# A change to a kernel

A Trainium2 kernel in raw Bass. Each change is traced through the code before it is run; then its result is given, and at the end why.

## The inputs

The reference program's inputs, by name, type and shape:

~~~text
x: float32 [2, 64, 64, 128]
L0_conv_w_qkv: float32 [128, 384]
L0_conv_b_qkv: float32 [384]
L0_conv_rpb: float32 [4, 13, 13]
L0_conv_w_proj: float32 [128, 128]
L0_conv_b_proj: float32 [128]
L1_attn_W: float32 [384, 128]
L1_attn_b: float32 [384]
L1_ffn_W: float32 [128, 128]
L1_ffn_V: float32 [128, 128]
L1_ffn_gamma: float32 [128]
L1_ffn_beta: float32 [128]
~~~

## The kernel

This version passes the check below. Parts that the changes do not touch are left out, as marked.

~~~python
import concourse.bass as bass
from concourse import mybir
from contextlib import ExitStack
def neighborhood_attention_linear_attention_rnn_kernel(
    nc: bass.Bass,
    x: bass.AP,
    w_qkv: bass.AP,
    b_qkv: bass.AP,
    rpb: bass.AP,
    w_proj: bass.AP,
    b_proj: bass.AP,
    attn_w: bass.AP,
# ... lines 13 to 22 left out
):
# ... lines 24 to 29 left out
    B, H, W, C = 2, 64, 64, 128
    NH, K = 4, 7
    HD = C // NH
    SCALE = HD ** -0.5
    PAD = K // 2
    HP, WP = H + 2 * PAD, W + 2 * PAD
    T = H * W
    NT = B * T // 128
    QR, QC = 4, 8
    Q = QR * QC
    KR, KC = QR + K - 1, QC + K - 1
    KEYS = KR * KC
    MAIN = 124
    REST = 20
    FIRST = KEYS - REST
    NEW = MAIN - FIRST
    NB = W // QC
    GBL = 128 // Q
    SB = H // QR
    ST = QR * W // 128
    HC = HD + 1
    VC = NH * HC
    GN_EPS, LN_EPS, BN_EPS, DEN_EPS = 1e-5, 1e-5, 1e-5, 1e-6
    G = 512
# ... lines 54 to 56 left out
    TG = G // 128
# ... lines 58 to 69 left out
    def wait(e, s, value):
        if not isinstance(value, int) or value > 0:
            e.wait_ge(s, value)
    with ExitStack() as whole:
# ... lines 74 to 77 left out
        def sem(name):
            return whole.enter_context(nc.semaphore(name))
        v_windows = nc.dram_tensor("v_windows", (B, NB + 2, HP, KC * VC), f32, kind="Internal").ap()
        t_map = nc.dram_tensor("t_map", (B * T, C), f32, kind="Internal").ap()
        rpb_pad = nc.dram_tensor("rpb_pad", (NH, 2 * K - 1, KC + QC - 1), f32, kind="Internal").ap()
        sb = tensors(whole)
        res = sb("res", [128, NT, C])
        ident = sb("ident", [128, 128])
# ... lines 86 to 113 left out
        def layernorm_vector(dve, norm, part):
# ... lines 115 to 122 left out
            nc.vector.tensor_tensor(diff, diff, diff, ALU.mult).then_inc(step, 1)
            nc.vector.tensor_scalar(var, var, 1.0 / C, LN_EPS, ALU.mult, ALU.add).then_inc(step, 1)
            nc.vector.tensor_scalar(mean, mean, 0.5, None, ALU.mult).then_inc(step, 1)
            dve.wait_ge(step, before + 6)
            nc.vector.scalar_tensor_tensor(out=var, in0=diff, scalar=0.25, in1=var,
                                           op0=ALU.mult, op1=ALU.add).then_inc(step, 1)
            dve.wait_ge(ln_root[norm], part + 1)
            nc.vector.reciprocal(rstd, std).then_inc(step, 1)
            dve.wait_ge(step, before + 8)
            nc.vector.scalar_tensor_tensor(out=ln_diff[:, t], in0=mean, scalar=-1.0, in1=rstd,
                                           op0=ALU.mult, op1=ALU.mult).then_inc(step, 1)
        def layernorm_scalar(act, norm, part):
            t = (EARLY, LATE)[part]
            act.wait_ge(ln_step[norm], part * LN_STEPS + 7)
            nc.scalar.activation(ln_std[:, t], ln_var[:, t], ACT.Sqrt).then_inc(ln_root[norm], 1)
        with ExitStack() as layer0:
            sb = tensors(layer0)
            q_map = sb("q_map", [128, NB, B * H, QC])
            k_map = sb("k_map", [128, B, HP, WP])
# ... lines 142 to 148 stand in the diff
            v_stored = [[sem(f"v_stored{b}{i}") for i in range(4)] for b in range(B)]
            v_border_set = sem("v_border_set")
            v_cleared = sem("v_cleared")
            bp_in = sem("bp_in")
            wp_in = sem("wp_in")
            def store_values(sp, g):
                b, s, r = g // GB, g % VT, PAD + g % GB * GR
                for src, j, c, n in ((v_tok[0::2, s, :, :], 1, PAD, TG),
                                     (v_tok[1::2, s, :, :], 1, PAD + TG, TG),
                                     (v_tok[1::2, s, TG - PAD:TG, :], 2, 0, PAD),
                                     (v_tok[0::2, s, 0:PAD, :], 0, KC - PAD, PAD)):
                    to = v_windows[b, j, r, :]
                    sp.dma_start(bass.AP(to.tensor, to.offset + c * VC,
                                         [[KC * VC, GR], [HP * KC * VC, NB], [1, n * VC]]),
                                 src.rearrange("p t c -> p (t c)")).then_inc(v_stored[b][s], 16)
            with ExitStack() as stage:
# ... lines 165 to 183 left out
                toeplitz = sb("toeplitz", [128, NH, KEYS])
# ... lines 185 to 214 left out
                GN_STEPS = 10
                FOLDS = 4
                with nc.Block() as block:
                    @block.sync
                    def _(sp):
                        sp.dma_start(ident[:], identity).then_inc(ident_in, 16)
                        for g in range(NG):
                            sp.dma_start(res[:, g * TG:(g + 1) * TG, :], x_tok[:, g * TG:(g + 1) * TG, :])\
                                .then_inc(x_in[g], 16)
                        sp.wait_ge(zero_set, 1)
                        n = PAD * VC
                        for b in range(B):
                            for r in (0, HP - PAD):
                                edge = v_windows[b, 1, r, :]
                                sp.dma_start(bass.AP(edge.tensor, edge.offset,
                                                     [[HP * KC * VC, NB], [n, KC], [1, n]]),
                                             zeros[0:NB * KC, :]).then_inc(v_border_set, 16)
                            for j, c in ((1, 0), (NB, KC - PAD)):
                                sp.dma_start(v_windows[b, j, PAD:PAD + H, c * VC:(c + PAD) * VC], zeros[0:H, :])\
                                    .then_inc(v_border_set, 16)
                        sp.dma_start(bias_tab[:, :, :, 0, :], window_mask).then_inc(mask_in, 16)
                        sp.dma_start(weights1[:, 0:3, :], attn_w.rearrange("(m p) c -> p m c", p=128))\
                            .then_inc(weights1_in, 16)
                        sp.dma_start(weights1[:, 3, :], ffn_w).then_inc(weights1_in, 16)
                        sp.dma_start(weights1[:, 4, :], ffn_v).then_inc(weights1_in, 16)
                        sp.dma_start(attn_bqk[:, 0:1], column(attn_b[0:C])).then_inc(weights1_in, 16)
                        sp.dma_start(attn_bqk[:, 1:2], column(attn_b[C:2 * C])).then_inc(weights1_in, 16)
                        sp.dma_start(attn_bv[:], row(attn_b[2 * C:3 * C]).partition_broadcast(128))\
                            .then_inc(weights1_in, 16)
                        sp.dma_start(tri[:], causal).then_inc(weights1_in, 16)
                        sp.dma_start(gamma_c[:], column(gamma)).then_inc(weights1_in, 16)
                        sp.dma_start(beta_c[:], column(beta)).then_inc(weights1_in, 16)
                        sp.dma_start(wp[:], w_proj).then_inc(wp_in, 16)
                        for g in range(NG - 1):
                            sp.wait_ge(v_out, g + 1)
                            store_values(sp, g)
                    @block.gpsimd
                    def _(pool):
# ... lines 253 to 260 left out
                        pool.dma_start(rpb_pad.rearrange("h a b -> (h a) b"),
                                       zeros[0:NH * (2 * K - 1), 0:KC + QC - 1]).then_inc(rpb_zeroed, 16)
                        nc.gpsimd.memset(v_tok[:], 1.0).then_inc(ones_set, 1)
                        for b in range(B):
                            for edge in (slice(0, PAD), slice(HP - PAD, HP)):
                                nc.gpsimd.memset(k_map[:, b, edge, :], 0.0).then_inc(k_border_set, 1)
                            for edge in (slice(0, PAD), slice(WP - PAD, WP)):
                                nc.gpsimd.memset(k_map[:, b, PAD:PAD + H, edge], 0.0).then_inc(k_border_set, 1)
                        nc.gpsimd.memset(v_rest[:], 0.0).then_inc(v_cleared, 1)
                        pool.wait_ge(rpb_zeroed, 16)
                        pool.dma_start(rpb_pad[:, :, QC - PAD - 1:QC - PAD - 1 + 2 * K - 1], rpb)\
                            .then_inc(rpb_placed, 16)
                        pool.wait_ge(rpb_placed, 16)
                        for i in range(QR):
                            for j in range(QC):
                                at = i * QC + j
                                pool.dma_start(
                                    toeplitz[at:at + 1, :, :].rearrange("p h (a b) -> p h a b", a=KR),
                                    rpb_pad[:, PAD - i:PAD - i + KR, QC - 1 - j:QC - 1 - j + KC].unsqueeze(0))\
                                    .then_inc(toeplitz_in, 16)
                        pool.wait_ge(toeplitz_in, 16 * Q)
                        for g in range(1, GBL):
                            pool.dma_start(toeplitz[g * Q:(g + 1) * Q], toeplitz[0:Q]).then_inc(toeplitz_spread, 16)
                        pool.wait_ge(mask_in, 16)
                        pool.wait_ge(toeplitz_spread, 16 * (GBL - 1))
                        for r in range(3):
                            for c in range(2):
                                nc.gpsimd.tensor_tensor(bias_tab[:, r, c, 1:NH],
                                                        bias_tab[:, r, c, 0:1].broadcast_to([128, NH - 1, KEYS]),
                                                        toeplitz[:, 1:NH], ALU.add).then_inc(bias_built, 1)
# ... lines 291 to 296 left out
                    def _(pe):
                        def turn(g):
                            pe.wait_ge(x_in[g], 16)
                            if g >= 2:
                                pe.wait_ge(xt_ready, g - 1)
                            to = ps_t[g % 2][:].rearrange("p (i n) -> p n i", i=TG)
                            for i in range(TG):
                                last = nc.tensor.transpose(to[:, i * 128 // TG:(i + 1) * 128 // TG, :],
                                                           res[:, g * TG + i, :], ident[:])
                            last.then_inc(transposed, 1)
# ... lines 307 to 323 left out
                        def project(g):
                            b, s = g // GB, g % 2
                            if g % GB == 0:
                                pe.wait_ge(folded, b * FOLDS + 1)
                            pe.wait_ge(xt_ready, g + 1)
                            cols = x_t[:, g * G:(g + 1) * G]
                            if g > 0:
                                pe.wait_ge(q_out, g)
                            nc.tensor.matmul(in_order(ps_q), wn[:, b, 0:C], cols, start=True, stop=True).then_inc(qk_mm, 1)
                            if g > 0:
                                pe.wait_ge(k_out, g)
                            nc.tensor.matmul(in_order(ps_k), wn[:, b, C:2 * C], cols, start=True, stop=True).then_inc(qk_mm, 1)
                            if g >= 2:
                                pe.wait_ge(v_out, g - 1)
                            for i in range(TG):
                                last = nc.tensor.matmul(ps_v[s][:, i, :], cols[:, i * 128:(i + 1) * 128],
                                                        wn[:, b, 2 * C:3 * C], start=True, stop=True)
                            last.then_inc(v_mm, 1)
                        def turn_weights():
                            pe.wait_ge(weights1_in, 16 * 9)
                            pe.wait_ge(xt_ready, NG)
                            for m in range(5):
                                last = nc.tensor.transpose(ps_t[m // 4][:, m % 4 * 128:(m % 4 + 1) * 128],
                                                           weights1[:, m, :], ident[:])
                            last.then_inc(weights1_turned, 1)
                        pe.wait_ge(ident_in, 16)
                        for g in range(NG):
                            turn(g)
# ... lines 352 to 354 left out
                        for g in range(NG):
                            project(g)
# ... lines 357 to 363 left out
                    def _(act):
# ... lines 365 to 371 left out
                        def queries(g):
# ... lines 373 to 376 left out
                            nc.scalar.activation(q_map[:, :, g * GR:(g + 1) * GR, :].rearrange("p j h c -> p h j c"),
                                                 ps_q[:].rearrange("p (h j c) -> p h j c", j=NB, c=QC), ACT.Identity,
                                                 bias=bqk_n[:, b, 0:1], scale=SCALE).then_inc(q_out, 1)
                        def keys(g):
                            b, r = g // GB, PAD + g % GB * GR
                            act.wait_ge(qk_mm, g * 2 + 2)
                            nc.scalar.activation(k_map[:, b, r:r + GR, PAD:PAD + W],
                                                 ps_k[:].rearrange("p (h w) -> p h w", w=W), ACT.Identity,
                                                 bias=bqk_n[:, b, 1:2]).then_inc(k_out, 1)
                        def copy_weights():
                            act.wait_ge(weights1_turned, 1)
                            nc.scalar.activation(weights1_t[:, 0:4, :].rearrange("p m c -> p (m c)"), ps_t[0][:],
                                                 ACT.Copy)
                            nc.scalar.activation(weights1_t[:, 4, :], ps_t[1][:, 0:128], ACT.Copy)\
# ... lines 391 to 396 left out
                        for g in range(NG):
                            if g == 4:
                                root(1)
                                nc.scalar.preload_act_table(ACT.Exp)
# ... lines 401 to 405 left out
                    def _(dve):
# ... lines 407 to 409 left out
                        def moments_of(b):
                            dve.wait_ge(gn_stats, (b + 1) * GB)
                            at, one = b * GN_STEPS, slice(b, b + 1)
                            nc.vector.bn_aggr(moments[:, b, :], gstats[:, b * GB:(b + 1) * GB, :]
                                              .rearrange("p g s -> p (g s)")).then_inc(gn_step, 1)
                            dve.wait_ge(gn_step, at + 1)
                            nc.vector.tensor_tensor(gsq[:, one], moments[:, b, 0:1], moments[:, b, 0:1], ALU.mult)\
                                .then_inc(gn_step, 1)
                            dve.wait_ge(gn_step, at + 2)
                            nc.vector.tensor_tensor(moments[:, b, 1:2], moments[:, b, 1:2], gsq[:, one], ALU.add)\
                                .then_inc(gn_step, 1)
                        def scales(b):
                            at, one = b * GN_STEPS, slice(b, b + 1)
                            dve.wait_ge(gn_group, b + 1)
                            nc.vector.tensor_copy(group[:, b, :], ps_g[:, 0:2]).then_inc(gn_step, 1)
                            dve.wait_ge(gn_step, at + 4)
                            nc.vector.tensor_tensor(gstd[:, one], group[:, b, 0:1], group[:, b, 0:1], ALU.mult)\
# ... lines 427 to 429 left out
                            dve.wait_ge(gn_step, at + 6)
# ... lines 431 to 434 left out
                            dve.wait_ge(gn_step, at + 8)
                            nc.vector.scalar_tensor_tensor(out=gshift[:, one], in0=group[:, b, 0:1], scalar=-1.0,
                                                           in1=gscale[:, one], op0=ALU.mult, op1=ALU.mult)\
                                .then_inc(gn_step, 1)
                            dve.wait_ge(weights_in, 16 * 5)
                            nc.vector.tensor_scalar(wn[:, b, :], wqkv[:], gscale[:, one], None, ALU.mult)\
                                .then_inc(folded, 1)
                            dve.wait_ge(gn_step, at + 9)
                            nc.vector.tensor_copy(gshift_cols[:, b, :], gshift[:, one].broadcast_to([128, 128]))\
                                .then_inc(gn_step, 1)
                        def biases(b):
# ... lines 446 to 449 left out
                            nc.vector.tensor_scalar(bqk_n[:, b, 0:1], bqk_n[:, b, 0:1], SCALE, None, ALU.mult)\
                                .then_inc(folded, 1)
                        def values(g):
# ... lines 453 to 456 left out
                            nc.vector.tensor_tensor(
                                v_tok[:, s].rearrange("p t (h c) -> p t h c", c=HC)[:, :, :, 0:HD],
                                ps_v[g % 2][:].rearrange("p t (h c) -> p t h c", c=HD),
                                bv_n[:, b, :].rearrange("p (h c) -> p h c", c=HD).unsqueeze(1)
                                .broadcast_to([128, TG, NH, HD]), ALU.add).then_inc(v_out, 1)
# ... lines 462 to 473 left out
                        for g in range(NG):
                            values(g)
                            if g == 2:
                                scales(1)
                            if g == 5:
                                biases(1)
                                dve.wait_ge(folded, 2 * FOLDS)
            with ExitStack() as stage:
                sb = tensors(stage)
                pb = banks(stage)
                STRIPS = B * SB
                SC = 2 * NH
                probs = sb("probs", [128, 2, 2, NH, KEYS])
                probs_rest = sb("probs_rest", [128, 2, 2, NH * REST])
                negmax = sb("negmax", [128, 2, 2, NH])
# ... lines 489 to 494 stand in the diff
                ps_s = [pb(f"ps_s{i}", [128, 512]) for i in range(NH)]
                ps_key = [pb(f"ps_key{i}", [128, NH, 128]) for i in range(2)]
# ... lines 497 to 508 stand in the diff
                inverted = sem("inverted")
                normalised = sem("normalised")
                o_turned = sem("o_turned")
                o_out = sem("o_out")
                v_in = [sem(f"v_in{i}") for i in range(VS)]
                projected = sem("projected")
                added = sem("added")
                bias_added = sem("bias_added")
                measured = sem("measured")
                def out_w(g):
                    return ps_o[:, g * VC:(g + 1) * VC]
                def out_p(i):
                    return ps_s[i][:, OC:OC + C]
# ... lines 522 to 537 stand in the diff
                            b, r, s = n // SB, n % SB, n % VS
                            if n >= VS:
                                sp.wait_ge(weighed, n - VS + 1)
                            win = v_windows[b, 1, r * QR, :]
                            sp.dma_start(v_main[:, s], bass.AP(win.tensor, win.offset,
                                                               [[VC, 128], [HP * KC * VC, NB], [1, VC]]))\
                                .then_inc(v_in[s], 16)
                            for h in range(NH):
                                sp.dma_start(v_rest[h * REST + NEW:(h + 1) * REST, s, :, h * HC:(h + 1) * HC],
# ... lines 547 to 552 stand in the diff
                            if n % SB == 0:
                                for s in range(VT):
                                    sp.wait_ge(v_stored[n // SB][s], 64 * (GB // VT))
                            load_values(n)
                            if n == 0:
# ... lines 558 to 567 stand in the diff
                                    for h in range(NH):
# ... lines 569 to 644 stand in the diff
                            r = n % SB
                            rows = 0 if r == 0 else 2 if r == SB - 1 else 1
                            for g in range(2):
                                for h in range(NH):
                                    nc.vector.tensor_tensor_reduce(
# ... lines 650 to 656 stand in the diff
                        def normalise(m):
                            dve.wait_ge(weighed, m + 1)
                            for g in range(2):
                                nc.vector.reciprocal(
                                    inverse[:, g, :],
# ... lines 662 to 672 stand in the diff
                            for i in range(ST):
                                last = nc.vector.tensor_tensor(res[:, m * ST + i, :], out_p(i), res[:, m * ST + i, :],
                                                               ALU.add)
                            last.then_inc(added, 1)
                        def measure(m):
# ... lines 678 to 683 stand in the diff
                            if n >= 5:
                                residual(n - 5)
                            if n < STRIPS:
                                bias(n)
                            if 1 <= n <= STRIPS:
                                main_out(n - 1)
                            if 2 <= n <= STRIPS + 1:
                                normalise(n - 2)
                            if n >= 5:
                                measure(n - 5)
                            if n == STRIPS + 2:
                                dve.wait_ge(measured, EARLY.stop)
                                layernorm_vector(dve, 0, 0)
                    @block.scalar
# ... lines 698 to 711 stand in the diff
                                .then_inc(rest_out, 1)
                        def strip_out(m):
                            act.wait_ge(o_turned, m + 1)
                            nc.scalar.activation(
# ... lines 716 to 721 stand in the diff
                                exponential(n, 1, range(NH // 2))
                            if 1 <= n <= STRIPS:
                                main_out(n - 1)
                            if n < STRIPS:
                                exponential(n, 1, range(NH // 2, NH))
                            if 1 <= n <= STRIPS:
                                rest(n - 1)
                            if n >= 3:
                                strip_out(n - 3)
                        nc.scalar.preload_act_table(ACT.Sqrt)
                        layernorm_scalar(act, 0, 0)
        with ExitStack() as stage:
            sb = tensors(stage)
            pb = banks(stage)
            z = sb("z", [128, 2, TG, C])
            z_t = sb("z_t", [128, 2, G])
# ... lines 738 to 782 left out
            def steps(e, ahead, step, between=None):
# ... lines 784 to 786 left out
                for b in range(B):
                    if b and between:
                        between()
                    with e.Fori(b * GB // 2 + (b == 0), (b + 1) * GB // 2 - (b == B - 1)) as r:
# ... lines 791 to 798 left out
            with nc.Block() as block:
                @block.gpsimd
                def _(pool):
                    nc.gpsimd.memset(v_one[:], 1.0).then_inc(one_set, 1)
                    pool.wait_ge(one_set, 1)
                    pool.sem_inc(q_ready, 2)
                    def combine(g, s):
                        pool.wait_ge(qk_read, g * 2 + 3)
                        pool.sem_inc(clip_begun, 1)
# ... lines 808 to 810 left out
                        wait(pool, n_made, g)
# ... lines 812 to 818 left out
                def _(pe):
                    pe.sem_inc(n_made, 1)
                    def turn_z(g, s):
                        pe.wait_ge(z_ready, g + 1)
                        for i in range(TG):
                            last = nc.tensor.transpose(ps_z[:, i, :], z[:, s, i, :], ident[:])
                        last.then_inc(z_turned, 1)
# ... lines 826 to 831 left out
                    def make_v(s):
                        for i in range(TG):
                            last = nc.tensor.matmul(ps_v[:, i, :], z_t[:, s, i * 128:(i + 1) * 128], attn_wt[:, 2, :],
                                                    start=True, stop=True)
                        last.then_inc(v_made, 1)
# ... lines 837 to 840 left out
                    def step(g, s):
# ... lines 842 to 847 left out
                        for i in range(TG):
                            t = slice(i * 128, (i + 1) * 128)
                            last = nc.tensor.matmul(ps_w[:, i, :], qk_t[:, s, 1, t], qk_t[:, s, 0, t],
                                                    start=True, stop=True)
                        last.then_inc(w_made, 1)
# ... lines 853 to 856 left out
                        for i in range(TG):
                            last = nc.tensor.transpose(ps_z[:, i, :], qk_t[:, s, 1, i * 128:(i + 1) * 128], ident[:])
                        last.then_inc(k_turned, 1)
# ... lines 860 to 867 left out
                        for i in range(TG):
                            if i == TG - 1 and not is_first(g):
                                pe.wait_ge(res_ready, g * TG - (TG - 2))
                            last = nc.tensor.matmul(kv_bank(i), k_tok[:, s, i, :], v_one[:, s, i, :],
                                                    start=True, stop=True)
                        last.then_inc(kv_made, 1)
                    def outputs(g, s):
# ... lines 875 to 877 left out
                        for i in range(TG):
                            nc.tensor.matmul(n_bank(i), weights[:, s, i, :], v_one[:, s, i, :], start=True, stop=False)
                            last = nc.tensor.matmul(n_bank(i), qk_t[:, s, 0, i * 128:(i + 1) * 128], kv[:, s, i, :],
                                                    start=False, stop=True)
                        last.then_inc(n_made, 1)
# ... lines 883 to 885 left out
                def _(act):
                    act.sem_inc(qk_read, 2)
                    act.sem_inc(k_out2, 1)
                    def normalise(g, s):
                        for i in range(TG):
                            t = g * TG + i
                            last = nc.scalar.activation(z[:, s, i, :], tile(res, t), ACT.Identity,
                                                        bias=z_shift[:, ds(t, 1)], scale=ln_rstd[:, ds(t, 1)])
                        last.then_inc(z_ready, 1)
# ... lines 895 to 898 left out
                    def exponentials(g, s):
                        for m, bank, free in ((0, ps_q, q_ready), (1, ps_k, k_ready)):
                            act.wait_ge(qk_made, g * 2 + (m + 1))
                            act.wait_ge(free, g + 1)
# ... lines 903 to 912 left out
                    def step(g, s):
# ... lines 914 to 916 left out
                        nc.scalar.activation(k_tok[:, s], ps_z[:], ACT.Copy).then_inc(k_out2, 1)
# ... lines 918 to 925 left out
                def _(sp):
                    for g in range(NG):
                        sp.wait_ge(res_ready, g * TG + (TG + 1))
# ... lines 929 to 931 left out
                def _(dve):
                    for i in range(TG):
                        last = nc.vector.tensor_scalar(z[:, 0, i, :], res[:, i, :], ln_mean[:, i:i + 1],
                                                       ln_rstd[:, i:i + 1], ALU.subtract, ALU.mult)
                    last.then_inc(z_ready, 1)
                    layernorm_vector(dve, 0, 1)
                    dve.wait_ge(one_set, 1)
                    dve.sem_inc(w_masked, 1)
                    dve.sem_inc(res_ready, 1)
                    dve.sem_inc(k_ready, 2)
# ... lines 942 to 953 left out
                    def outputs(g):
# ... lines 955 to 963 left out
                        for i in reversed(range(TG)):
                            t = g * TG + i
                            nc.vector.scalar_tensor_tensor(out=tile(res, t), in0=n_bank(i)[:, 0:C],
                                                           scalar=den[:, i:i + 1], in1=tile(res, t),
                                                           op0=ALU.mult, op1=ALU.add).then_inc(res_ready, 1)
# ... lines 969 to 1009 left out
        with ExitStack() as stage:
# ... lines 1011 to 1037 left out
            ps_x = [pb(f"ps4_x{i}", [128, G]) for i in range(2)]
# ... lines 1039 to 1073 left out
            def normalise(e, i, tiles, ready):
# ... lines 1075 to 1077 left out
                for k in tiles:
                    t = i * TG + k
                    last = e.tensor_scalar(z[:, i % 2, k, :], res[:, t, :], ln_mean[:, t:t + 1],
                                           ln_rstd[:, t:t + 1], ALU.subtract, ALU.mult)
                last.then_inc(ready, 1)
            with nc.Block() as block:
                @block.sync
                def _(sp):
                    for b in range(B):
                        sp.wait_ge(t_stored[b], GB * 16)
                        sp.dma_start(chunked[:, b], t_chunks[:, b]).then_inc(chunked_in[b], 16)
                    first = 0
                    for s in ENDS:
                        sp.wait_ge(y_added, 2 + s + 1)
# ... lines 1092 to 1101 left out
                def _(pe):
                    def turn(g, s, pair=0):
                        pe.wait_ge(z_ready_v, g + 1)
                        pe.wait_ge(z_ready_p, g + 1)
                        if s == 0:
                            pe.wait_ge(z_ready_a, pair + 1)
                        pe.wait_ge(z_out, g + 1)
                        for i in range(TG):
                            last = nc.tensor.transpose(ps_a[s][:, i, :], z[:, s, i, :], ident[:])
                        last.then_inc(z_turned, 1)
# ... lines 1112 to 1126 left out
                    nc.tensor.transpose(ps_w, w_scaled[:], ident[:]).then_inc(wn_turned, 1)
# ... lines 1128 to 1131 left out
                    def turn_state(b, s):
                        nc.tensor.transpose(ps_a[s][:, b, :], latest[:, b, s, :], ident[:]).then_inc(y_turned, 1)
# ... lines 1134 to 1158 left out
                    nc.tensor.transpose(ps_1[0:1, 0:128], worst[:], ident[:]).then_inc(gap_turned, 1)
                @block.scalar
                def _(act):
                    act.sem_inc(z_out, 2)
                    def normalise_one(i):
                        t = i * TG + A_TILE
                        nc.scalar.activation(z[:, i % 2, A_TILE, :], res[:, t, :], ACT.Identity,
                                             bias=ln_diff[:, t:t + 1], scale=ln_rstd[:, t:t + 1])\
# ... lines 1167 to 1182 left out
                    nc.scalar.activation(wn_t[:], ps_w, ACT.Copy).then_inc(wn_ready, 1)
                    act.wait_ge(bn_step, 6)
                    act.wait_ge(constants_set, 2)
                    for b in range(B):
                        act.sem_inc(warmed[b], 1)
# ... lines 1188 to 1193 left out
                    for s in range(L):
                        for b in range(B):
                            act.wait_ge(step_made[b], s + 1)
                            nc.scalar.activation(latest[:, b, s % 2, :], ps_r[b][s % 2][:], ACT.Sigmoid,
                                                 bias=bshift[:]).then_inc(step_done[b], 1)
                @block.vector
                def _(dve):
                    dve.sem_inc(wx_read, 2)
                    def statistics(g, s):
                        dve.wait_ge(wx_made, g + 1)
                        nc.vector.bn_stats(tile(bstats, g), ps_x[s][:]).then_inc(wx_read, 1)
# ... lines 1205 to 1221 left out
                    nc.vector.scalar_tensor_tensor(out=bshift[:], in0=bmv[:, 0:1], scalar=bscale[:],
                                                   in1=gamma_c[:], op0=ALU.mult, op1=ALU.mult).then_inc(bn_step, 1)
                    dve.wait_ge(bn_step, 5)
                    nc.vector.tensor_tensor(bshift[:], beta_c[:], bshift[:], ALU.subtract).then_inc(bn_step, 1)
                    dve.sem_inc(y_added, 2)
# ... lines 1227 to 1243 left out
            with nc.Block() as block:
                @block.sync
                def _(sp):
                    sp.wait_ge(y_stored, 16 * len(ENDS))
# ... lines 1248 to 1268 left out
                def _(act):
                    flag = act.alloc_register("act_apart")
                    act.reg_load(flag, apart[0:1, 0:1])
                    with act.If_ne(flag, 0):
                        act.wait_ge(single_start, 1)
                        act.sem_inc(single_done, 1)
# ... lines 1275 to 1284 left out
                        for b in range(B):
                            with act.Fori(0, L) as i:
                                nc.scalar.activation(one_step[:], half(states, i, b), ACT.Copy).then_inc(single_done, 1)
                                act.wait_ge(single_made, i + (T + 1 + b * L))
                                act.wait_ge(y_stored, i * 16 + 16 * (len(ENDS) + b * L))
                                nc.scalar.activation(one_out[:], ps_1[:, 0:128], ACT.Copy).then_inc(single_out, 1)
# ... lines 1291 to 1299 left out
def _window_mask():
# ... lines 1301 to 1303 left out
    def inside(first, n, keys):
        at = first + np.arange(n)
# ... lines 1306 to 1312 left out
    for g in range(groups):
        for a, r in enumerate(rows):
            for half in range(side):
                at = half * groups + g
# ... lines 1317 to 1340 left out
~~~

## The check

Each version is built for the chip and then run in the instruction-level simulator with its race detector on. The run must end, and the outputs must be finite and agree with the reference within bounds. A version can fail by a data race, a semaphore race, a deadlock, NaN or inf, wrong values, a read of memory that it has not written, or a refusal by the build. The simulator fills memory that was never written with NaN and refuses most reads of bytes that still belong to an earlier tile.

## Change 1, to the kernel above

~~~diff
--- before.py
+++ after.py
@@ -142,7 +142,7 @@
             bias_tab = sb("bias_tab", [128, 3, 2, NH, KEYS])
             wp = sb("wp", [128, C])
             bp = sb("bp", [128, C])
-            VS = 3
+            VS = 2
             v_rest = sb("v_rest", [NH * REST, VS, NB, VC])
             VT = 4
             v_tok = sb("v_tok", [128, VT, TG, VC])
@@ -489,6 +489,8 @@
                 main_t = sb("main_t", [128, 2, 2, NH, 128])
                 rest_t = sb("rest_t", [NH * REST, 2, 2, 128])
                 v_main = sb("v_main", [128, VS, NB, VC])
+                q_now = sb("q_now", [128, 2, NB, Q])
+                k_now = sb("k_now", [128, 2, KR, WP])
                 inverse = sb("inverse", [128, 2, NH])
                 o_n = sb("o_n", [128, 2, 2, C])
                 o_t = sb("o_t", [128, 2, QR * W])
@@ -497,12 +499,14 @@
                 ps_x = pb("ps_x", [128, 4, 128])
                 ps_o = pb("ps_o", [128, 512])
                 OC = 2 * KEYS
+                q_placed = sem("q_placed")
+                k_placed = sem("k_placed")
                 scored = sem("scored")
-                biased = sem("biased")
-                exponentiated = sem("exponentiated")
+                biased = [sem(f"biased{i}") for i in range(2)]
+                exponentiated = [sem(f"exponentiated{g}") for g in range(2)]
+                BIASED = 8 * (1 + NH)
                 gathered = sem("gathered")
                 turned = sem("turned")
-                main_out_a = sem("main_out_a")
                 main_out_v = sem("main_out_v")
                 rest_out = sem("rest_out")
                 weighed = sem("weighed")
@@ -522,16 +526,35 @@
                 with nc.Block() as block:
                     @block.gpsimd
                     def _(pool):
+                        def place_queries(n):
+                            nc.gpsimd.tensor_copy(q_now[:, n % 2].rearrange("p j (r c) -> p j r c", r=QR),
+                                                  q_map[:, :, n * QR:(n + 1) * QR, :]).then_inc(q_placed, 1)
+                        def place_keys(n):
+                            b, r = n // SB, n % SB * QR
+                            nc.gpsimd.tensor_copy(k_now[:, n % 2], k_map[:, b, r:r + KR, :]).then_inc(k_placed, 1)
+                        def gather(n, g):
+                            pool.wait_ge(exponentiated[g], n + 4)
+                            last = nc.gpsimd.tensor_copy(probs_rest[:, n % 2, g, :].rearrange("p (h k) -> p h k", h=NH),
+                                                         probs[:, n % 2, g, :, FIRST:KEYS])
+                            if g == 1:
+                                last.then_inc(gathered, 1)
+                        pool.sem_inc(gathered, 3)
+                        for n in range(2):
+                            place_keys(n)
+                            place_queries(n)
                         pool.wait_ge(bp_in, 16)
                         for n in range(STRIPS):
+                            if n + 2 < STRIPS:
+                                pool.wait_ge(scored, n + 1)
+                                place_keys(n + 2)
+                            gather(n, 0)
+                            if n + 2 < STRIPS:
+                                place_queries(n + 2)
+                            gather(n, 1)
                             t = slice(n * ST, (n + 1) * ST)
                             nc.gpsimd.tensor_tensor(res[:, t, :], res[:, t, :],
                                                     bp[:].unsqueeze(1).broadcast_to([128, ST, C]), ALU.add)\
                                 .then_inc(bias_added, 1)
-                            for g in range(2):
-                                pool.wait_ge(exponentiated, n * SC + (g + 1) * NH)
-                                nc.gpsimd.tensor_copy(probs_rest[:, n % 2, g, :].rearrange("p (h k) -> p h k", h=NH),
-                                                      probs[:, n % 2, g, :, FIRST:KEYS]).then_inc(gathered, 1)
                     @block.sync
                     def _(sp):
                         def load_values(n):
@@ -547,6 +570,7 @@
                                              bass.AP(win.tensor, win.offset + MAIN * VC + h * HC,
                                                      [[VC, REST - NEW], [HP * KC * VC, NB], [1, HC]]))\
                                     .then_inc(v_in[s], 16)
+                        sp.sem_inc(v_in[1], BIASED)
                         sp.wait_ge(v_border_set, 16 * 4 * B)
                         sp.wait_ge(v_cleared, 1)
                         for n in range(STRIPS):
@@ -558,10 +582,38 @@
                                 store_values(sp, NG - 1)
                     @block.tensor
                     def _(pe):
-                        def score(n):
-                            if n > 0:
-                                pe.wait_ge(biased, n * SC)
-                            b, r = n // SB, n % SB
+                        def turn_output(n, s):
+                            pe.wait_ge(o_out, n + 2)
+                            pe.wait_ge(normalised, n + 2)
+                            for g in range(2):
+                                last = nc.tensor.transpose(ps_x[:, 2 + g, :], o_n[:, 1 - s, g, :], ident[:])
+                            last.then_inc(o_turned, 1)
+                        def turn(n, s):
+                            for g in range(2):
+                                pe.wait_ge(exponentiated[g], n + 3)
+                                for h in range(NH):
+                                    last = nc.tensor.transpose(ps_key[g][0:MAIN, h, :], probs[:, 1 - s, g, h, 0:MAIN],
+                                                               ident[:])
+                                last.then_inc(turned, 1)
+                            pe.wait_ge(gathered, n + 3)
+                            for g in range(2):
+                                last = nc.tensor.transpose(ps_x[0:NH * REST, g, :], probs_rest[:, 1 - s, g, :], ident[:])
+                            last.then_inc(turned, 1)
+                        def project(n, s, scores=True):
+                            pe.wait_ge(o_out, n + 2)
+                            if scores:
+                                pe.wait_ge(biased[0], BIASED * (n + 1))
+                            else:
+                                pe.wait_ge(added, n - 4)
+                            for i in range(ST):
+                                last = nc.tensor.matmul(out_p(i), o_t[:, s, i * 128:(i + 1) * 128],
+                                                        wp[:], start=True, stop=True)
+                            last.then_inc(projected, 1)
+                        def score(n, s):
+                            pe.wait_ge(wp_in, 16)
+                            wait(pe, biased[1], BIASED * (n + 1))
+                            pe.wait_ge(k_placed, n + 2)
+                            pe.wait_ge(q_placed, n + 2)
                             for g in range(2):
                                 for j in range(GBL):
                                     at = g * GBL + j
@@ -569,76 +621,55 @@
                                         hd = slice(h * HD, (h + 1) * HD)
                                         last = nc.tensor.matmul(
                                             ps_s[h][j * Q:(j + 1) * Q, g * KEYS:(g + 1) * KEYS],
-                                            q_map[hd, at, n * QR:(n + 1) * QR, :].rearrange("p r c -> p (r c)"),
-                                            k_map[hd, b, r * QR:r * QR + KR, at * QC:at * QC + KC],
+                                            q_now[hd, 1 - s, at, :], k_now[hd, 1 - s, :, at * QC:at * QC + KC],
                                             start=True, stop=True, tile_position=(h * HD, j * Q))
                             last.then_inc(scored, 1)
-                        def weigh(m):
-                            s = m % VS
-                            pe.wait_ge(v_in[s], (m // VS + 1) * 16 * (1 + NH))
-                            pe.wait_ge(main_out_a, m + 1)
-                            pe.wait_ge(main_out_v, m + 1)
-                            pe.wait_ge(rest_out, m + 1)
-                            if m > 0:
-                                pe.wait_ge(normalised, 2 * m)
+                        def weigh(n, s):
+                            pe.wait_ge(v_cleared, 1)
+                            pe.wait_ge(v_in[1 - s], BIASED * (n + 1))
+                            pe.wait_ge(rest_out, n + 2)
+                            pe.wait_ge(main_out_v, n + 2)
+                            pe.wait_ge(normalised, n + 3)
                             for g in range(2):
                                 for j in range(GBL):
                                     q = slice(j * Q, (j + 1) * Q)
-                                    nc.tensor.matmul(out_w(g)[q, :], rest_t[:, m % 2, g, q], v_rest[:, s, g * GBL + j, :],
+                                    nc.tensor.matmul(out_w(g)[q, :], rest_t[:, 1 - s, g, q],
+                                                     v_rest[:, 1 - s, g * GBL + j, :],
                                                      start=True, stop=False, tile_position=(0, j * Q))
                                 for h in range(NH):
                                     for j in range(GBL):
                                         q, hc = slice(j * Q, (j + 1) * Q), slice(h * HC, (h + 1) * HC)
-                                        last = nc.tensor.matmul(out_w(g)[q, hc], main_t[0:MAIN, m % 2, g, h, q],
-                                                                v_main[0:MAIN, s, g * GBL + j, hc],
+                                        last = nc.tensor.matmul(out_w(g)[q, hc], main_t[0:MAIN, 1 - s, g, h, q],
+                                                                v_main[0:MAIN, 1 - s, g * GBL + j, hc],
                                                                 start=False, stop=(h == NH - 1),
                                                                 tile_position=(0, j * Q))
                             last.then_inc(weighed, 1)
-                        def turn_output(m):
-                            pe.wait_ge(normalised, 2 * m + 2)
-                            for g in range(2):
-                                last = nc.tensor.transpose(ps_x[:, 2 + g, :], o_n[:, m % 2, g, :], ident[:])
-                            last.then_inc(o_turned, 1)
-                        def turn(m):
-                            for g, free in ((0, main_out_a), (1, main_out_v)):
-                                pe.wait_ge(exponentiated, m * SC + (g + 1) * NH)
-                                if m > 0:
-                                    pe.wait_ge(free, m)
-                                for h in range(NH):
-                                    last = nc.tensor.transpose(ps_key[g][0:MAIN, h, :], probs[:, m % 2, g, h, 0:MAIN],
-                                                               ident[:])
-                                last.then_inc(turned, 1)
-                            pe.wait_ge(gathered, 2 * m + 2)
-                            for g in range(2):
-                                last = nc.tensor.transpose(ps_x[0:NH * REST, g, :], probs_rest[:, m % 2, g, :], ident[:])
-                            last.then_inc(turned, 1)
-                        def project(m):
-                            pe.wait_ge(o_out, m + 1)
-                            n = m + 4
-                            if n < STRIPS:
-                                pe.wait_ge(biased, n * SC + NH + ST)
-                            elif m > 0:
-                                pe.wait_ge(added, m)
-                            for i in range(ST):
-                                last = nc.tensor.matmul(out_p(i), o_t[:, m % 2, i * 128:(i + 1) * 128],
-                                                        wp[:], start=True, stop=True)
-                            last.then_inc(projected, 1)
-                        pe.wait_ge(wp_in, 16)
-                        for n in range(STRIPS + 4):
-                            if n < STRIPS:
-                                score(n)
-                            if 2 <= n <= STRIPS + 1:
-                                weigh(n - 2)
-                            if 2 <= n <= STRIPS + 1:
-                                pe.wait_ge(rest_out, n - 1)
-                            if 4 <= n <= STRIPS + 3:
-                                pe.wait_ge(o_out, n - 3)
-                            if 3 <= n <= STRIPS + 2:
-                                turn_output(n - 3)
-                            if 1 <= n <= STRIPS:
-                                turn(n - 1)
-                            if n >= 4:
-                                project(n - 4)
+                        for n in range(-1, 4):
+                            if n >= 3:
+                                turn_output(n, n % 2)
+                            if n >= 1:
+                                turn(n, n % 2)
+                            score(n, n % 2)
+                            if n >= 1:
+                                weigh(n, n % 2)
+                        with pe.Fori(2, STRIPS // 2 - 1) as r:
+                            for s in range(2):
+                                n = r * 2 + s
+                                turn_output(n, s)
+                                turn(n, s)
+                                project(n, s)
+                                score(n, s)
+                                weigh(n, s)
+                        for n in range(STRIPS - 2, STRIPS + 4):
+                            if n < STRIPS + 3:
+                                turn_output(n, n % 2)
+                            if n < STRIPS + 1:
+                                turn(n, n % 2)
+                            project(n, n % 2, n < STRIPS)
+                            if n < STRIPS - 1:
+                                score(n, n % 2)
+                            if n < STRIPS + 1:
+                                weigh(n, n % 2)
                     @block.vector
                     def _(dve):
                         def bias(n):
@@ -650,7 +681,7 @@
                                         out=probs[:, n % 2, g, h, :], in0=ps_s[h][:, g * KEYS:(g + 1) * KEYS],
                                         in1=bias_tab[:, rows, g, h, :], scale=-1.0, scalar=3.0e38,
                                         op0=ALU.add, op1=ALU.min,
-                                        accum_out=negmax[:, n % 2, g, h:h + 1]).then_inc(biased, 1)
+                                        accum_out=negmax[:, n % 2, g, h:h + 1]).then_inc(biased[h // 2], BIASED // 4)
                         def main_out(m):
                             dve.wait_ge(turned, 3 * m + 2)
                             nc.vector.tensor_copy(main_t[0:MAIN, m % 2, 1], ps_key[1][0:MAIN]).then_inc(main_out_v, 1)
@@ -662,11 +693,11 @@
                                     out_w(g).rearrange("p (h c) -> p h c", c=HC)[:, :, HD]).then_inc(inverted, 1)
                             for g in range(2):
                                 dve.wait_ge(inverted, 2 * m + g + 1)
-                                nc.vector.tensor_tensor(
+                                last = nc.vector.tensor_tensor(
                                     o_n[:, m % 2, g, :].rearrange("p (h c) -> p h c", c=HD),
                                     out_w(g).rearrange("p (h c) -> p h c", c=HC)[:, :, 0:HD],
-                                    inverse[:, g, :].unsqueeze(2).broadcast_to([128, NH, HD]), ALU.mult)\
-                                    .then_inc(normalised, 1)
+                                    inverse[:, g, :].unsqueeze(2).broadcast_to([128, NH, HD]), ALU.mult)
+                            last.then_inc(normalised, 1)
                         def residual(m):
                             dve.wait_ge(bias_added, m + 1)
                             dve.wait_ge(projected, m + 1)
@@ -678,6 +709,8 @@
                             dve.wait_ge(added, m + 1)
                             for t in range(m * ST, (m + 1) * ST):
                                 nc.vector.bn_stats(ln_stats[:, t, :], res[:, t, :]).then_inc(measured, 1)
+                        dve.sem_inc(main_out_v, 2)
+                        dve.sem_inc(normalised, 4)
                         for n in range(STRIPS + 5):
                             if n < STRIPS:
                                 dve.wait_ge(scored, n + 1)
@@ -698,14 +731,14 @@
                     def _(act):
                         def exponential(n, g, heads):
                             for h in heads:
-                                act.wait_ge(biased, n * SC + g * NH + h + 1)
-                                nc.scalar.activation(probs[:, n % 2, g, h, :], probs[:, n % 2, g, h, :], ACT.Exp,
-                                                     bias=negmax[:, n % 2, g, h:h + 1], scale=-1.0)\
-                                    .then_inc(exponentiated, 1)
+                                act.wait_ge(biased[h // 2], n * BIASED + (g * 2 + h % 2 + 1) * (BIASED // 4))
+                                last = nc.scalar.activation(probs[:, n % 2, g, h, :], probs[:, n % 2, g, h, :], ACT.Exp,
+                                                            bias=negmax[:, n % 2, g, h:h + 1], scale=-1.0)
+                                if h == NH - 1:
+                                    last.then_inc(exponentiated[g], 1)
                         def main_out(m):
                             act.wait_ge(turned, 3 * m + 1)
-                            nc.scalar.activation(main_t[0:MAIN, m % 2, 0], ps_key[0][0:MAIN], ACT.Copy)\
-                                .then_inc(main_out_a, 1)
+                            nc.scalar.activation(main_t[0:MAIN, m % 2, 0], ps_key[0][0:MAIN], ACT.Copy)
                         def rest(m):
                             act.wait_ge(turned, 3 * m + 3)
                             nc.scalar.activation(rest_t[:, m % 2], ps_x[0:NH * REST, 0:2, :], ACT.Copy)\
@@ -716,6 +749,10 @@
                                 o_t[:, m % 2, :].rearrange("p (r j c) -> p j r c", r=QR, j=NB),
                                 ps_x[:, 2:4, :].rearrange("p g (j r c) -> p (g j) r c", j=GBL, r=QR), ACT.Copy)\
                                 .then_inc(o_out, 1)
+                        act.sem_inc(o_out, 5)
+                        act.sem_inc(exponentiated[0], 3)
+                        act.sem_inc(exponentiated[1], 3)
+                        act.sem_inc(rest_out, 2)
                         for n in range(STRIPS + 3):
                             if n < STRIPS:
                                 exponential(n, 0, range(NH))
~~~

### Trace

1. Hunks in order.
 - `VS` goes from 3 to 2. This touches `v_rest`, `v_main`, the `v_in` list and the `n >= VS` wait.
 - New `q_now` and `k_now`.
 - New `q_placed` and `k_placed`. `biased` and `exponentiated` become pairs, `BIASED` is added, and `main_out_a` is dropped.
 - Pool: placing copies, a reordered gather, and `gathered` counted once a strip from 3.
 - SP: `sem_inc(v_in[1], BIASED)`.
 - PE: rotated into a prologue, a `Fori` and a tail.
 - DVE: `biased` increments of 10, `normalised` once a strip, presets 2 and 4.
 - ACT: fewer increments, presets 5, 3, 3, 2.

2. Constants: QR=4, QC=8, KR=10, KC=14, KEYS=140, SB=16, STRIPS=32, ST=2, VC=132, FIRST=120, NEW=4, BIASED=40. New bytes per partition: `q_now` 2·8·32·4 = 2048 and `k_now` 2·10·70·4 = 5600, total 7648. Saved: one slot each of `v_rest` and `v_main`, 2·4224 = 8448. The second stage shrinks by 800 bytes, so space is no concern.

3. PE strips covered. The prologue is n=-1..3, `pe.Fori(2, STRIPS // 2 - 1)` gives r=2..14 and so n=4..29, and the tail is 30..35.
 - score handles strip n+1: n=-1..30 gives 0..31.
 - turn and weigh handle n-1: n=1..32 gives 0..31.
 - turn_output handles n-3: n=3..34 gives 0..31.
 - project handles n-4: n=4..35 gives 0..31.
 Each strip appears once. Slots: strips n-1, n+1 and n-3 have parity 1-s, and n-4 has parity s, as the operands say. At n=-1, Python gives s=1 and so slot 0.

4. Are the placed operands ready and safe to replace? Strip n+1 waits for `k_placed` and `q_placed` at n+2, which are placements 0..n+1. At n=-1 that is 1, met by the opening pool loop. Pool overwrites slot n%2 with strip n+2 only after `pool.wait_ge(scored, n + 1)`, when strip n has been scored. `place_queries(n + 2)` follows that wait too. Source `q_map[:, :, n*4:(n+1)*4, :]` is [128,8,4,8], and the destination view is p j r c of the same shape. For keys both sides are [128,10,70]. All are SBUF, legal for GpSimd. The old score(0) read both maps with no wait in this block, so their production is ordered by the block boundary.

5. `v_in`. One load is 16·5 = 80. For strip m=n-1 the wait is 40(m+2). Strip 0 waits for 80, strip 2 for 160. Strip 1 waits for 120 = 40+80, and strip 31 for 1320 = 40+16·80. A later load to a slot waits for `weighed` ≥ m+1, after the earlier slot wait has passed. Thus no other load can fill a partial count, the danger the Trainium skill's DMA page names for two DMAs sharing a semaphore.

6. The same page's rule table asks that a DMA semaphore be 0 at first DMA use and waited at multiples of 16; `v_in[1]` starts at 40 and is waited at 120. Arithmetically the full count still needs all five transfers. Whether the builder checks this mixture is not shown. It stays an open build risk, with no printed refusal.

7. Increments of 10. `then_inc(biased[h // 2], BIASED // 4)` gives, for pair 0, g0h0=10, g0h1=20, g1h0=30, g1h1=40. ACT waits for n·40+(g·2+h%2+1)·10, the same sequence. The Trainium skill's overview speaks of compute increments by 1, so an immediate of 10 is a second build risk. The `sem_inc(..., 2)` calls show larger steps only for sequencer increments. No printed check rejects it.

8. Does score wait for banks 0 and 1 while watching only `biased[1]`? The last bias instruction is g=1, h=3, and it brings `biased[1]` to 40(n+1). VectorE's queue is strict FIFO, so the h=0 and h=1 reads precede it. The residual read of banks 0 and 1 also precedes that bias in the DVE loop.

9. project(n) writes columns 280..407 of banks 0 and 1. It waits for `biased[0]` ≥ 40(n+1), so both readers of strip n there are finished. Residual(n-5) came before bias(n). In the tail, n=32 waits for `added` ≥ 28, whose reads cover strip 27.

10. With `main_out_a` removed, can turn(n) overwrite `ps_key[0]` while ACT still reads strip n-2? `exponentiated[0]` at n+3 does not cover it, because ACT issues `main_out(n-2)` after exponential(n-1, 0). But weigh(n-1) on PE already waited for `rest_out` ≥ n+1 = 2+(n-1), hence rest(n-2), which follows main_out(n-2) on ACT. The same wait covers the ACT half of `main_t`. For DVE, `main_out_v` ≥ n+2 covers strip n-1 before turn(n+1).

11. The `ps_x` bank. turn_output(n) waits for `o_out` ≥ n+2 = 5+(n-3), so strip_out(n-4) is done, and the earlier weigh covers rest(n-2). Then turn writes columns 0:2. ACT's strip_out(n-3) comes after rest(n-1), which waits for `turned` 3n, so it cannot meet those transposes. At n=34, `o_out` ≥ 36 covers strip_out(30).

12. `ps_o`. `normalised` ≥ n+3 = 4+(n-1) means strip n-2 was normalised before strip n-1 is weighed. turn_output needs n+2 = 4+(n-2), strip n-3. The single increment on the g=1 multiply follows g=0 in DVE order.

13. `gathered` ≥ n+3 is 3+n, strip n-1. The increment sits on the g=1 copy only. Each Q7 core takes its share in order and both copies stay in their own partitions, so g=0 is complete too. `exponentiated[g]` ≥ n+4 in gather(n) is 3+(n+1). `probs`, `negmax` and `probs_rest` are rewritten only after scored(n), which PE issues after turning strip n-2.

14. Deadlock, middle trip n=10. PE turn_output needs DVE iteration 9 and ACT iteration 9. Turn needs exponentials and gather of 9. Project needs bias(10), which needs scored(10) from PE trip 9. Score of 11 needs placement 11 from pool trip 9, which needs scored(9). Weigh(9) needs normalise(8) in DVE trip 10, after main_out(9), already fed by turn. SP's load 9 needs weighed(7). No cycle. In the tail all counts stop at strip 31.

15. Presets are issued by the same engine that increments later, at its start, so waits see them before its real increments. `BIASED * (n + 1)` with a loop value needs the expression to accept an integer on the left; the printed code does not settle this.

16. The forecast is a pass. The riskiest access is PE's rewriting of `ps_key[0]` without `main_out_a`, closed by `pe.wait_ge(rest_out, n + 2)` in the previous weigh. What remains is a possible builder refusal of the step 10 increment or of the preset on a DMA semaphore.

Verdict before the run: it passes the check (chance of passing: 77 in 100).

### Result

The version passed the check. It also gave the right result on a Trainium2 chip.

## Why change 1 passed

A near version failed with a data race:

~~~text
PsumBankConflict: PSUM bank conflict (core 0): PE WRITE(ps_s0) and the earlier DVE READ(ps_s0) both use PSUM bank 0, partitions 0-31, and nothing orders them: the earlier instruction is DVE instruction #61 and engine PE is only synchronized with DVE instructions through #60.
[cut]
~~~

From that version to this one:

~~~diff
--- before.py
+++ after.py
@@ -612,5 +612,5 @@
                         def score(n, s):
                             pe.wait_ge(wp_in, 16)
-                            pe.wait_ge(biased[1], BIASED * (n + 1))
+                            wait(pe, biased[1], BIASED * (n + 1))
                             pe.wait_ge(k_placed, n + 2)
                             pe.wait_ge(q_placed, n + 2)
@@ -710,5 +710,4 @@
                             for t in range(m * ST, (m + 1) * ST):
                                 nc.vector.bn_stats(ln_stats[:, t, :], res[:, t, :]).then_inc(measured, 1)
-                        dve.sem_inc(biased[1], BIASED)
                         dve.sem_inc(main_out_v, 2)
                         dve.sem_inc(normalised, 4)
@@ -733,5 +732,5 @@
                         def exponential(n, g, heads):
                             for h in heads:
-                                act.wait_ge(biased[h // 2], (n + h // 2) * BIASED + (g * 2 + h % 2 + 1) * (BIASED // 4))
+                                act.wait_ge(biased[h // 2], n * BIASED + (g * 2 + h % 2 + 1) * (BIASED // 4))
                                 last = nc.scalar.activation(probs[:, n % 2, g, h, :], probs[:, n % 2, g, h, :], ACT.Exp,
                                                             bias=negmax[:, n % 2, g, h:h + 1], scale=-1.0)
~~~

The tightest place is PE reusing the four `ps_s` banks: `score(n, s)` writes strip n+1 over the scores that DVE's `bias(n)` reads. The deciding rule is the bank rule of the Trainium skill's PSUM page, and the message applies it: PE and DVE may not touch one bank and quadrant unordered.

The line that orders them is `wait(pe, biased[1], BIASED * (n + 1))`. `biased[1]` starts at 0 and gains four tens a strip, so 40(n+1) is reached only by the g=1, h=3 instruction of `bias(n)`. That is the last of its eight, and VectorE's strict FIFO puts the `ps_s0` reads before it. At n=-1 the value is 0, nothing has been read yet, and the helper skips the wait.

The near version preset `biased[1]` with `dve.sem_inc(biased[1], BIASED)`. ACT's waits were shifted by `h // 2` to match, but PE's wait stayed at `BIASED * (n + 1)`. It was therefore met one strip early: at n=0 the preset alone gave 40. The message shows this, a PE write to `ps_s0` against DVE's read #61 with PE synchronized only through #60. Likely #61 is the first read of `bias(0)`; left-out DVE lines prevent a count.

The trace in hindsight. The forecast was right. Step 8 decided it: it asks whether watching only `biased[1]` protects banks 0 and 1, and closes it by the last bias instruction and DVE order. It does not mention that the count holds because `biased[1]` has no preset, nor the skipped wait at n=-1. The result settles the doubts in steps 6, 7 and 15: the build took a preset on `v_in[1]` with a wait at 120, increments of 10, and `BIASED * (n + 1)` with a loop value. The chip run gave the right result with them too. Step 10's `ps_key[0]` argument also holds, through `rest_out`. Step 2 leans on left-out lines: its four bytes per element assume the dtype that the left-out `sb` helper gives by default.

To carry over. When a change rotates a loop and presets semaphores, recompute every waiter of each semaphore with its starting value, and check at the first trips that a wait guarding PSUM reuse needs the reader's real increments rather than the preset.
